# A change to a kernel

A Trainium2 kernel in raw Bass. Each change is traced through the code before it is run; then its result is given, and at the end why.

## The inputs

From the reference program:

~~~python
kernel_name = 'mk_flamingo_gated_d1_seqx_r4_15d10f'
~~~

The reference program's inputs, by name, type and shape:

~~~text
x: float32 [8, 100, 1024]
ctx_4096: float32 [8, 361, 1024]
g_xattn: float32 [1]
g_ffn: float32 [1]
L0_xattn_Wq: float32 [1024, 4096]
L0_xattn_Wk: float32 [1024, 1024]
L0_xattn_Wv: float32 [1024, 1024]
L0_xattn_Wo: float32 [4096, 1024]
L0_xattn_q_norm_w: float32 [128]
L0_xattn_k_norm_w: float32 [128]
L0_ffn_router_w: float32 [8, 1024]
L0_ffn_router_b: float32 [8]
L0_ffn_A: float32 [8, 16, 1024]
L0_ffn_Bm: float32 [8, 1024, 16]
~~~

## The kernel

This version passes the check below. Parts that the changes do not touch are left out, as marked.

~~~python
from contextlib import ExitStack
import numpy as np
import concourse.bass as bass
from concourse import mybir
F32 = mybir.dt.float32
F32R = mybir.dt.float32r
U32 = mybir.dt.uint32
ACT = mybir.ActivationFunctionType
ALU = mybir.AluOpType
AX = mybir.AxisListType
P = 128
B = 8
NQ = 100
# ... lines 14 to 17 left out
C = D // P
HD = 128
H = 32
G = 8
R = H // G
HALVES = 2
GH = G // HALVES
KT = 4
ROWS = [121, 120, 120, NQ]
OFF = [0, 121, 241, NC]
RMAX = max(ROWS)
QW = R * NQ
KW = GH * HD
STAGES = HALVES * B
TH = 2
TB = B // TH
TW = TB * NQ
E = 8
ER = 128
AE = ER + E
# ... lines 38 to 40 left out
def build(nc, x, ctxT, Wq, Wkv, Wo, AR, BmT, vecs, rows, out):
    with ExitStack() as ctx:
        def sem(name):
            return ctx.enter_context(nc.semaphore(name))
        def sb(stack, name, shape, dt=F32):
            return stack.enter_context(nc.sbuf_tensor(name, shape, dt))
        xnT_d = nc.dram_tensor("xnT_d", [B, P, C, NQ], F32).ap()
        q_d = nc.dram_tensor("q_d", [G, P, B, QW], F32).ap()
# ... lines 49 to 78 left out
        w_hi = sb(bst, "w_hi", [P, C, 2 * KW], F32R)
        w_lo = sb(bst, "w_lo", [P, C, 2 * KW], F32R)
# ... lines 81 to 83 left out
        with ExitStack() as a2:
# ... lines 85 to 89 left out
            qo = sb(a2, "qo", [P, B, R, NQ])
            sq = sb(a2, "sq", [P, TH, TW])
        with ExitStack() as b2:
# ... lines 93 to 99 stand in the diff
            k_n = sb(b2, "k_n", [P, KT, HD])
            kT_hi = sb(b2, "kT_hi", [P, NKE], F32R)
            kT_lo = sb(b2, "kT_lo", [P, NKE], F32R)
            v_hi = sb(b2, "v_hi", [P, KT, HD], F32R)
            v_lo = sb(b2, "v_lo", [P, KT, HD], F32R)
            pr = sb(b2, "pr", [P, 2, R, NK])
            pT_hi = sb(b2, "pT_hi", [P, KT, QW], F32R)
            pT_lo = sb(b2, "pT_lo", [P, KT, QW], F32R)
            ao = sb(b2, "ao", [P, 2, QW])
        with ExitStack() as c2:
# ... lines 110 to 128 left out
            hw = sb(c2, "hw", [P, ER])
            hwT = sb(c2, "hwT", [P, NQ])
# ... lines 131 to 148 stand in the diff
        tanh_done = sem("tanh_done")
        cffn_done = sem("cffn_done")
# ... lines 151 to 159 left out
        xt_lo_done = sem("xt_lo_done")
        xnT_stored = sem("xnT_stored")
# ... lines 162 to 169 left out
        ms_done = sem("ms_done")
        rqt_done = sem("rqt_done")
# ... lines 172 to 177 stand in the diff
        kv_hi_done = sem("kv_hi_done")
        kv_lo_done = sem("kv_lo_done")
        k_proj_done = sem("k_proj_done")
        v_proj_done = sem("v_proj_done")
        k_raw_done = sem("k_raw_done")
        ksq_done = sem("ksq_done")
        v_raw_done = sem("v_raw_done")
# ... lines 185 to 201 left out
        exp_done = sem("exp_done")
# ... lines 203 to 205 left out
        pT_hi_done = sem("pT_hi_done")
        pT_lo_done = sem("pT_lo_done")
        pv_done = sem("pv_done")
        ao_done = sem("ao_done")
        ao_stored = [sem("ao_stored0"), sem("ao_stored1")]
        wo_in = [sem("wo_in0"), sem("wo_in1")]
        wo_hi_done = sem("wo_hi_done")
        wo_lo_done = sem("wo_lo_done")
        wo_used = sem("wo_used")
# ... lines 215 to 243 left out
        def later(n, k):
            return not isinstance(n, int) or n >= k
# ... lines 246 to 256 left out
        def projects(s):
            return not isinstance(s, int) or s + 1 < STAGES
# ... lines 259 to 264 left out
        def wstage(c):
            flat = kv_raw[:].rearrange("p t k -> p (t k)")
            return flat[:, (c % 2) * 2 * KW:(c % 2 + 1) * 2 * KW]
# ... lines 268 to 270 left out
        def _(sp):
# ... lines 272 to 299 left out
            def load_kv(n, t):
                if later(n, 1):
                    sp.wait_ge(kv_lo_done, 4 * (n - 1) + t + 1)
                dst = kv_raw[:, t, 0:C * ROWS[t]]
                if t < KT - 1:
                    cols = slice(C * OFF[t], C * (OFF[t] + ROWS[t]))
                    src = ctxT[n % B, :, cols] if isinstance(n, int) else \
                        ctxT[bass.ds(n % B, 1), :, cols].rearrange("o p k -> p (o k)")
                else:
                    src = xnT_d[n % B].rearrange("p c k -> p (c k)") if isinstance(n, int) else \
                        xnT_d[bass.ds(n % B, 1)].rearrange("o p c k -> p (o c k)")
                sp.dma_start(dst, src).then_inc(kv_in[t], 16)
            sp.wait_ge(w_lo_done, C)
            sp.wait_ge(xnT_stored, 16 * B)
# ... lines 314 to 318 left out
            def load_q(s, j, half):
# ... lines 320 to 322 left out
                else:
                    sp.wait_ge(qo_stored, 16 * G)
                if isinstance(s, int):
                    src = q_d[half * GH + j, :, s % B]
                else:
                    src = q_d[half * GH + j, :, bass.ds(s - B * half, 1)].rearrange("p o q -> p (o q)")
                sp.dma_start(q_raw[:], src).then_inc(q_in, 16)
            def store_attn(s, j):
                u = 4 * s + j
                sp.wait_ge(ao_done, u + 1)
                dst = at_d[s, j] if isinstance(s, int) else at_d[bass.ds(s, 1), j].rearrange("o p q -> p (o q)")
                sp.dma_start(dst, ao[:, j % 2]).then_inc(ao_stored[j % 2], 16)
# ... lines 335 to 338 left out
            def chunk(th, nh, gp, k):
                m = 16 * th + 8 * nh + 2 * gp + k
                if later(m, 2):
                    sp.wait_ge(wo_lo_done, 2 * m - 2)
                if isinstance(gp, int):
                    g = 2 * gp + k
                    wsrc = Wo[nh, g]
                    asrc = at_g[g // GH, TB * th:TB * th + TB, g % GH].rearrange("b p q -> p b q")
                else:
# ... lines 348 to 372 stand in the diff
                    if j >= 1:
                        store_attn(s, j - 1)
# ... lines 375 to 382 stand in the diff
                sp.dma_start(xr[0:NQ, t % 2], x[t]).then_inc(xr_in[t % 2], 16)
# ... lines 384 to 399 stand in the diff
                t = c // 4
                chunk(1, c // G, c % G // 2, c % 2)
# ... lines 402 to 416 left out
        def _(pool):
# ... lines 418 to 438 left out
            def key_rms(n, par):
                for t in range(KT):
# ... lines 441 to 446 left out
                    pool.tensor_tensor(rk[:, par, t, :], msk[:, t, :], mhalf[:, 0:GH], ALU.pow).then_inc(rk_done, 1)
# ... lines 448 to 458 left out
        def _(pe):
            def three(o, lh, ll, rh, rl, start, stop):
                pe.matmul(o, lh, rh, start=start, stop=False)
                pe.matmul(o, lh, rl, start=False, stop=False)
                return pe.matmul(o, ll, rh, start=False, stop=stop)
            pe.wait_ge(pool_consts, 5)
            for b in range(B):
# ... lines 466 to 468 left out
                for c in range(C):
                    bank = ps[4 + 2 * (b % 2) + c // 4]
                    mm = pe.transpose(bank[:, (c % 4) * NQ:(c % 4 + 1) * NQ], xa[0:NQ, b, c * P:(c + 1) * P],
                                      ident[0:NQ, 0:NQ])
                mm.then_inc(xt_done, 1)
            def squares(h, th, i):
# ... lines 475 to 477 left out
                for b in range(TB):
                    mm = pe.matmul(ps[4 + i % 2][0:NQ, TB * th + b:TB * th + b + 1],
                                   sq[:, th, b * NQ:(b + 1) * NQ], ones[:], start=True, stop=True)
                mm.then_inc(ss_done, 1)
            def queries(g):
                for i in range(R):
                    h = 4 * g + i
                    pe.wait_ge(wq_lo_done, h + 1)
                    for th in range(TH):
                        if isinstance(g, int) and g == 0 and i == 0:
                            pe.wait_ge(xt_lo_done, TB * (th + 1))
# ... lines 489 to 491 left out
                        for c in range(C):
                            mm = three(o, wq_hi[:, i % 2, c], wq_lo[:, i % 2, c],
                                       xT_hi[:, c, th * TW:(th + 1) * TW], xT_lo[:, c, th * TW:(th + 1) * TW],
                                       c == 0, c == C - 1)
                        mm.then_inc(q_done, 1)
                        if th == 0 and later(h, 1):
                            squares(h - 1, 1, i + 1)
                        if th == 1:
                            squares(h, 0, i)
            queries(0)
# ... lines 502 to 507 stand in the diff
                if n == 0:
                    pe.wait_ge(kv_lo_done, v + 1)
                    if later(v, 1):
                        pe.wait_ge(ksq_done, v)
# ... lines 512 to 519 stand in the diff
                if n == 3:
                    mm.then_inc(k_proj_done, 1)
                if n == 7:
                    mm.then_inc(v_proj_done, 1)
            def turn_keys(u):
# ... lines 525 to 530 stand in the diff
                mm.then_inc(kt_done, 1)
            def scores(u, i, last=False):
                if i == 0:
# ... lines 534 to 556 stand in the diff
                pe.wait_ge(pT_lo_done, 4 * u + t + 1)
                if t == 0:
                    pe.wait_ge(v_lo_done, u + 1)
                    if later(u, 1):
                        pe.wait_ge(ao_done, u)
                r = ROWS[t]
                mm = three(ps[BPV][:, 0:QW], v_hi[0:r, t], v_lo[0:r, t], pT_hi[0:r, t], pT_lo[0:r, t],
                           t == 0, t == KT - 1)
                if t == KT - 1:
                    mm.then_inc(pv_done, 1)
            def slot(s, j, half, attend, project):
                u = 4 * s + j
                prev = attend and later(u, 1)
                par = (j + 1) % 2
                nhalf = 1 if isinstance(s, int) and s == B - 1 else half
# ... lines 572 to 586 stand in the diff
                    c_(0)
                if attend:
                    turn_keys(u)
                if prev:
                    turn_probs(u - 1, par, 0)
                if new_weights:
# ... lines 593 to 622 left out
            for j in range(KT):
                slot(-1, j, 0, False, True)
            pe.wait_ge(rq_done, H)
# ... lines 626 to 647 stand in the diff
                pe.wait_ge(oT_act, m)
            def turn_out(t):
                e, prev = experts_bank(t), bank_user(t)
                if t % TB == 0:
                    accumulators_free(t // TB + 1, 0)
# ... lines 653 to 655 left out
                for c in range(C):
                    mm = pe.transpose(ps[e + c // 4][0:NQ, (c % 4) * P:(c % 4 + 1) * P],
                                      oT[t // TB][:, c, (t % TB) * NQ:(t % TB + 1) * NQ], ident[:])
                mm.then_inc(t1_done, 1)
            def turn_y(t):
# ... lines 661 to 664 left out
                for c in range(C):
                    mm = pe.transpose(ps[e + 2 + c // 4][:, (c % 4) * NQ:(c % 4 + 1) * NQ],
                                      y[0:NQ, t % 2, c * P:(c + 1) * P], ident[0:NQ, 0:NQ])
                mm.then_inc(t2_done, 1)
            def low_rank(t):
# ... lines 670 to 673 left out
                for c in range(C):
                    mm = pe.matmul(ps[experts_bank(t)][0:NQ, 0:AE], yT[:, t % 2, c], ar[:, c],
                                   start=(c == 0), stop=(c == C - 1))
                mm.then_inc(ae_done, 1)
# ... lines 678 to 680 left out
            def up(t):
                pe.wait_ge(hwT_done, t + 1)
# ... lines 683 to 698 stand in the diff
                    accumulators_free(1, c // G)
                chunk(1, c // G, c % G // 2, c % 2, first=c % G == 0, last=c % G == G - 1,
                      between=(lambda: up(t - 1)) if c % 4 == 0 and t else None)
                (turn_out, turn_y, low_rank, turn_h)[c % 4](t)
            up(TB - 1)
            a, b = TB, TB + 1
# ... lines 705 to 725 left out
        def _(act):
            act.wait_ge(consts_in, 32)
            act.activation(gates_t[:], rowc[:, 0:2], ACT.Tanh).then_inc(tanh_done, 1)
            def wq_split(g, i):
# ... lines 730 to 733 left out
                act.activation(wq_hi[:, k], wq_raw[:, k], ACT.Copy).then_inc(wq_hi_done, 1)
            wq_split(0, 0)
            wq_split(0, 1)
            for b in range(B):
                act.wait_ge(xt_done, b + 1)
                for n in range(2):
                    ins = act.activation(xT_raw[:, b, 4 * n:4 * n + 4].rearrange("p c q -> p (c q)"),
                                         ps[4 + 2 * (b % 2) + n][:, 0:4 * NQ], ACT.Copy)
# ... lines 742 to 756 stand in the diff
                    for th in range(TH):
                        act.wait_ge(q_done, 2 * h + th + 1)
                        if later(h, 1):
                            act.wait_ge(ss_done, 2 * (h - 1) + th + 1)
                        act.activation(sq[:, th], ps[2 * (i % 2) + th][:, 0:TW], ACT.Square).then_inc(sq_done, 1)
# ... lines 762 to 769 stand in the diff
            queries(G - 1)
            def kv_split(n, t):
                w = 4 * n + t
                act.wait_ge(kv_in[t], 16 * (n + 1))
                if later(w, 4):
                    act.wait_ge(v_proj_done, w - 3)
                act.activation(kv_hi[:, t, :, 0:ROWS[t]], raw_tile(t), ACT.Copy).then_inc(kv_hi_done, 1)
# ... lines 777 to 779 left out
            def q_split(u):
                act.wait_ge(q_in, 16 * (u + 1))
                if later(u, 1):
                    act.wait_ge(s_done, 4 * u)
                act.activation(q_hi[:], q_raw[:], ACT.Copy).then_inc(q_hi_done, 1)
            def chunk_weights(th, nh, gp, k):
                m = 16 * th + 8 * nh + 2 * gp + k
# ... lines 787 to 795 stand in the diff
            def slot(s, j, par, half, attend, project):
                u, v = 4 * s + j, 4 * s + 4 + j
# ... lines 798 to 804 stand in the diff
                    if i == 0 and later(u, 2):
# ... lines 806 to 825 stand in the diff
                        p_split(0)
                        p_split(1)
                    exps(0)
                    if prev:
                        p_split(2)
                if project:
                    act.wait_ge(k_proj_done, v + 1)
                    if j == 0 and later(s, 1):
                        act.wait_ge(kn_done, 4 * s)
                    act.activation(k_raw[:, 1 - par, j], ps[BK][:, 0:KW], ACT.Copy).then_inc(k_raw_done, 1)
                    if later(v, 1):
                        act.wait_ge(ssk_done, v)
                    act.activation(ksq[:], ps[BK][:, 0:KW], ACT.Square, scale=float(HD) ** -0.5).then_inc(ksq_done, 1)
# ... lines 839 to 844 left out
                if prev:
                    act.wait_ge(pv_done, u)
                    if later(u, 3):
                        act.wait_ge(ao_stored[1 - j % 2], 16 * (2 * s + (-1, 0, 0, 1)[j]))
                    act.activation(ao[:, 1 - j % 2], ps[BPV][:, 0:QW], ACT.Copy).then_inc(ao_done, 1)
                if splits(s, j):
                    kv_split(s + 1 if j == 0 else s + 2, (j + 3) % 4)
                if attend:
                    act.wait_ge(v_raw_done, 4 * s + 4)
                    if prev:
                        act.wait_ge(pv_done, u)
# ... lines 856 to 863 stand in the diff
                        act.wait_ge(v_lo_done, 4 * s)
                    act.activation(v_raw[:, 1 - par, j], ps[BV][:, 0:KW], ACT.Copy).then_inc(v_raw_done, 1)
            for j in range(KT):
                slot(-1, j, 1, 0, False, True)
            q_split(0)
            stages(act, lambda s, par, half: [slot(s, j, par, half, True, projects(s)) for j in range(GH)])
# ... lines 870 to 879 stand in the diff
                    act.activation(oT[th][:, 4 * nh + n], ps[n][:, 0:TW], ACT.Copy).then_inc(oT_act, 1)
            def turned_y(t):
# ... lines 882 to 884 left out
                for n in range(2):
                    act.activation(yT[:, t % 2, 4 * n:4 * n + 4].rearrange("p c q -> p (c q)"), ps[experts_bank(t) + 2 + n][:, 0:4 * NQ],
                                   ACT.Copy).then_inc(yT_done, 1)
# ... lines 888 to 892 left out
            def turned_h(t):
                act.wait_ge(t3_done, t + 1)
# ... lines 895 to 908 stand in the diff
                    turned_h(t - 1)
                if n < 2 * G:
                    chunk_weights(1, n // G, n % G // 2, n % 2)
# ... lines 912 to 928 left out
        def _(dve):
# ... lines 930 to 934 left out
            def wq_split(k, h):
                dve.wait_ge(wq_hi_done, h + 1)
                dve.tensor_tensor(wq_lo[:, k], wq_raw[:, k], wq_hi[:, k], ALU.subtract).then_inc(wq_lo_done, 1)
# ... lines 938 to 947 left out
            def latent_split(b):
                dve.wait_ge(xt_hi_done, b + 1)
                dve.tensor_tensor(xT_lo[:, :, b * NQ:(b + 1) * NQ], xT_raw[:, b], xT_hi[:, :, b * NQ:(b + 1) * NQ],
                                  ALU.subtract).then_inc(xt_lo_done, 1)
            stats(0)
            for b in range(B):
# ... lines 954 to 957 left out
                dve.tensor_scalar(xa[0:NQ, b], xa[0:NQ, b], mv[0:NQ, b, 0:1], rstd[0:NQ, b, 1:2],
                                  ALU.subtract, ALU.mult).then_inc(xn_done, 1)
                if b == 1:
                    wq_split(0, 0)
                    wq_split(1, 1)
# ... lines 963 to 972 stand in the diff
                    dve.wait_ge(rqt_done, h - 3)
                dve.tensor_scalar(ms[0:NQ, i % R], ps[4 + i % 2][0:NQ, 0:B], 1.0 / HD, RMS_EPS,
                                  ALU.mult, ALU.add).then_inc(ms_done, 1)
            def keep_rms(h, i):
                dve.wait_ge(rqt_done, h + 1)
                dst = rq[0:NQ, h] if isinstance(h, int) else rq[0:NQ, bass.ds(h, 1)].rearrange("p o b -> p (o b)")
                dve.tensor_scalar(dst, rqt[0:NQ, i % R], 1.0, None, ALU.mult).then_inc(rq_done, 1)
            def queries(g):
                for i in range(R):
                    h = 4 * g + i
                    for th in range(TH):
# ... lines 984 to 991 left out
                        if th == 0 and later(h, 1):
                            mean_squares(h - 1, i + 3)
                        if th == 1 and later(h, 2):
                            keep_rms(h - 2, i + 2)
# ... lines 996 to 1003 stand in the diff
            queries(G - 1)
            mean_squares(H - 1, R - 1)
            keep_rms(H - 2, R - 2)
            def kv_split(w, t):
                dve.wait_ge(kv_hi_done, w + 1)
                dve.tensor_tensor(kv_lo[:, t, :, 0:ROWS[t]], raw_tile(t), kv_hi[:, t, :, 0:ROWS[t]],
                                  ALU.subtract).then_inc(kv_lo_done, 1)
# ... lines 1011 to 1013 left out
            def normalise_keys(s, j, par):
# ... lines 1015 to 1019 left out
                dve.tensor_tensor(k_n[:], k_raw[:, par, :, j * HD:(j + 1) * HD],
                                  rk[:, par, :, j:j + 1].to_broadcast([P, KT, HD]), ALU.mult).then_inc(kn_done, 1)
            def q_split(u):
                dve.wait_ge(q_hi_done, u + 1)
                dve.tensor_tensor(q_lo[:], q_raw[:], q_hi[:], ALU.subtract).then_inc(q_lo_done, 1)
            def query_scales(s, j, half):
                u = 4 * s + j
                if later(u, 1):
                    dve.wait_ge(exp_done, 4 * u)
# ... lines 1029 to 1031 left out
                if isinstance(s, int):
                    src = rq[0:NQ, h0:h0 + R, s % B]
                else:
                    src = rq[0:NQ, h0:h0 + R, bass.ds(s - B * half, 1)].rearrange("p h o -> p (h o)")
                dve.tensor_scalar(rqs[0:NQ], src, 1.0, None, ALU.mult).then_inc(rqs_done, 1)
                dve.tensor_scalar(nrq[0:NQ], src, -1.0, None, ALU.mult).then_inc(nrq_done, 1)
# ... lines 1038 to 1048 stand in the diff
            def slot(s, j, par, half, attend, project):
                u, v, w = 4 * s + j, 4 * s + 4 + j, 4 * s + 7 + j
# ... lines 1051 to 1058 stand in the diff
                    dve.tensor_reduce(mx[0:NQ, i:i + 1], ps[sbank(i, not project)][0:NQ, 0:NK], AX.X, ALU.max).then_inc(mx_done, 1)
                    if i == 0:
                        dve.wait_ge(nrq_done, u + 1)
                        dve.wait_ge(rqs_done, u + 1)
                    dve.wait_ge(mx_done, a + 1)
                    dve.tensor_tensor(nm[0:NQ, i:i + 1], mx[0:NQ, i:i + 1], nrq[0:NQ, i:i + 1], ALU.mult).then_inc(nm_done, 1)
                def scale(i):
                    a = 4 * u + i
                    dve.wait_ge(exp_done, a + 1)
                    dve.reciprocal(rr[0:NQ, i:i + 1], rs[0:NQ, i:i + 1]).then_inc(rr_done, 1)
# ... lines 1069 to 1090 stand in the diff
                    if j + 1 < GH:
                        normalise_keys(s, j + 1, par)
                    if prev:
                        p_split(1)
                    maxima(0)
# ... lines 1096 to 1101 left out
                if project:
                    dve.wait_ge(ksq_done, v + 1)
# ... lines 1104 to 1106 left out
                if attend and project:
# ... lines 1108 to 1113 left out
                    scale(3)
                if splits(s, j):
                    kv_split(w, (j + 3) % 4)
                if attend:
                    dve.wait_ge(v_hi_done, u + 1)
# ... lines 1119 to 1126 stand in the diff
            normalise_keys(0, 0, 0)
            stages(dve, lambda s, par, half: [slot(s, j, par, half, True, projects(s)) for j in range(GH)])
# ... lines 1129 to 1136 stand in the diff
                    dve.tensor_copy(oT[th][:, 4 * nh + n], ps[n][:, 0:TW]).then_inc(oT_dve, 1)
            def residual(t):
                dve.wait_ge(t1_done, t + 1)
# ... lines 1140 to 1149 left out
            def norm(t):
# ... lines 1151 to 1154 left out
                dve.tensor_scalar(y[0:NQ, t % 2], x1[0:NQ, t % 3], mv[0:NQ, t, 0:1], mv2[0:NQ, t, 1:2],
                                  ALU.subtract, ALU.mult).then_inc(y_done, 1)
# ... lines 1157 to 1188 left out
            def final(t):
# ... lines 1190 to 1193 left out
                    dve.wait_ge(x2_stored[t % 2], 16 * (t // 2))
                for n in range(2):
# ... lines 1196 to 1209 stand in the diff
                if c % 4 == 1:
                    residual(t)
                if c % 4 == 3:
                    route_top(t)
                if n < 2 * G:
# ... lines 1215 to 1269 left out
~~~

## The check

Each version is built for the chip and then run in the instruction-level simulator with its race detector on. The run must end, and the outputs must be finite and agree with the reference within bounds. A version can fail by a data race, a semaphore race, a deadlock, NaN or inf, wrong values, a read of memory that it has not written, or a refusal by the build. The simulator fills memory that was never written with NaN and refuses most reads of bytes that still belong to an earlier tile. The race detector takes semaphore waits and drains, with what follows from them, as order. Queue order serves between TensorE's matmuls and transposes, except in the row-tile case below; on another engine it does not order a compute instruction's write after an earlier compute instruction's read, whatever the distance. It also counts as data races, when nothing orders them, two engines on one PSUM bank and 32-partition quadrant, reads included; two matmuls from different row tiles of one tiling mode into one bank and quadrant; and two Pool instructions in which different Q7 cores both read or both write the same 16 partitions, the cores being counted from each operand's start partition. A wait on an engine's compute instruction covers its earlier compute instructions. Most reads of SBUF or PSUM bytes last written under another tensor's name are refused, padding included.

## Change 1, to the kernel above

~~~diff
--- before.py
+++ after.py
@@ -93,7 +93,7 @@
             k_raw = sb(b2, "k_raw", [P, 2, KT, KW])
             v_raw = sb(b2, "v_raw", [P, 2, KT, KW])
             ksq = sb(b2, "ksq", [P, KW])
-            w_raw = sb(b2, "w_raw", [P, 2, 2 * KW])
+            w_raw = sb(b2, "w_raw", [P, 4, KW])
             q_raw = sb(b2, "q_raw", [P, QW])
             q_hi = sb(b2, "q_hi", [P, QW], F32R)
             q_lo = sb(b2, "q_lo", [P, QW], F32R)
@@ -131,18 +131,25 @@
             x2 = sb(c2, "x2", [P, 2, D])
         bst.close()
         c1 = ctx.enter_context(ExitStack())
-        wo_raw = sb(c1, "wo_raw", [P, 2, R, 512])
-        at_raw = sb(c1, "at_raw", [P, 2, TB, QW])
         wo_hi = sb(c1, "wo_hi", [P, 2, R, 512], F32R)
         wo_lo = sb(c1, "wo_lo", [P, 2, R, 512], F32R)
         at_hi = sb(c1, "at_hi", [P, 2, TB, QW], F32R)
         at_lo = sb(c1, "at_lo", [P, 2, TB, QW], F32R)
+        at_raw1 = sb(c1, "at_raw1", [P, TB, QW])
+        gap = 2 * C * 2 * KW - 4 * R * 512 - 5 * TB * QW
+        sb(c1, "gap", [P, gap])
+        wo_raw0 = sb(c1, "wo_raw0", [P, R, 512])
+        at_raw0 = sb(c1, "at_raw0", [P, TB, QW])
+        wo_raw1 = sb(c1, "wo_raw1", [P, R, 512])
+        wo_raw, at_raw = (wo_raw0, wo_raw1), (at_raw0, at_raw1)
         oT1 = sb(c1, "oT1", [P, C, TW])
         oT = (oT0, oT1)
         ps = [ctx.enter_context(nc.psum_tensor(f"bank{i}", [P, 512], F32)) for i in range(8)]
         BK, BV, BS, BPT, BPV, BKT = 0, 1, (2, 3), (4, 5), 6, 7
         def sbank(i, last):
-            return (BS + (BK, BV))[i] if last else BS[i % 2]
+            return (BPT[0], BKT)[i % 2] if last else BS[i % 2]
+        def ptbank(t, last):
+            return BPT[1] if last else BPT[t % 2]
         consts_in = sem("consts_in")
         pool_consts = sem("pool_consts")
         wqk_done = sem("wqk_done")
@@ -172,6 +179,7 @@
         rq_done = sem("rq_done")
         pad_done = sem("pad_done")
         w_in = [sem("w_in0"), sem("w_in1")]
+        w2_in = [sem(f"w2_in{i}") for i in range(4)]
         w_hi_done = sem("w_hi_done")
         w_lo_done = sem("w_lo_done")
         kv_in = [sem(f"kv_in{t}") for t in range(KT)]
@@ -348,25 +356,33 @@
                     wsrc = Wo[nh, bass.ds(2 * gp + k, 1)].rearrange("o p i n -> p (o i) n")
                     asrc = at_g[bass.ds(gp // 2, 1), TB * th:TB * th + TB, bass.ds(gp % 2 * 2 + k, 1)]\
                         .rearrange("h b o p q -> p (h b o) q")
-                sp.dma_start(wo_raw[:, k], wsrc).then_inc(wo_in[k], 16)
-                sp.dma_start(at_raw[:, k], asrc).then_inc(wo_in[k], 16)
+                sp.dma_start(wo_raw[k][:], wsrc).then_inc(wo_in[k], 16)
+                sp.dma_start(at_raw[k][:], asrc).then_inc(wo_in[k], 16)
             def stage(s, par, half):
                 for j in range(GH):
                     if j == 0 and isinstance(s, int) and s == B - 1:
-                        for c in range(C):
-                            if c >= 2:
-                                sp.wait_ge(w_lo_done, C + c - 1)
-                            sp.dma_start(w_raw[:, c % 2], Wkv[1, :, c]).then_inc(w_in[c % 2], 16)
+                        for n in range(2 * C):
+                            if n >= 4:
+                                sp.wait_ge(w_lo_done, C + n - 3)
+                            cols = slice(n // C * KW, (n // C + 1) * KW)
+                            sp.dma_start(w_raw[:, n % 4], Wkv[1, :, n % C, cols]).then_inc(w2_in[n % 4], 16)
                     if splits(s, 1):
                         load_kv(s + 2, j)
-                    if isinstance(s, int) and s == STAGES - 1 and j == 0:
-                        sp.wait_ge(v_proj_done, 4 * STAGES)
+                    if isinstance(s, int) and s == STAGES - 2 and j == 1:
+                        sp.wait_ge(kv_lo_done, 4 * STAGES)
                         sp.wait_ge(ao_stored[0], 32 * (B + TB))
                         sp.wait_ge(ao_stored[1], 32 * (B + TB))
                         chunk(0, 0, 0, 0)
-                        chunk(0, 0, 0, 1)
                     if j + 1 < GH:
                         load_q(s, j + 1, half)
+                        if not projects(s):
+                            if j == 0:
+                                sp.wait_ge(v_proj_done, 4 * STAGES)
+                            chunk(0, 0, j, 1)
+                            chunk(0, 0, j + 1, 0)
+                    elif not projects(s):
+                        chunk(0, 0, j, 1)
+                        chunk(0, 1, 0, 0)
                     elif projects(s):
                         last_of_half = isinstance(s, int) and s == B - 1
                         load_q(s + 1, 0, 1 if last_of_half else half)
@@ -375,8 +391,7 @@
                     elif later(s, 1):
                         store_attn(s - 1, GH - 1)
             stages(sp, stage)
-            chunk(0, 0, 1, 0)
-            chunk(0, 0, 1, 1)
+            chunk(0, 1, 0, 1)
             sp.wait_ge(ao_done, 4 * STAGES)
             sp.dma_start(at_d[STAGES - 1, GH - 1], ao[:, 1]).then_inc(ao_stored[1], 16)
             def load_x(t):
@@ -384,16 +399,13 @@
             def store(t):
                 sp.wait_ge(x2_done, 2 * t + 2)
                 sp.dma_start(out[t], x2[0:NQ, t % 2]).then_inc(x2_stored[t % 2], 16)
-            with sp.Fori(2, G // 2) as gp:
-                chunk(0, 0, gp, 0)
-                chunk(0, 0, gp, 1)
             sp.wait_ge(ao_stored[0], 16 * 2 * STAGES)
             sp.wait_ge(ao_stored[1], 16 * 2 * STAGES)
             sp.dma_start(ar[:], AR).then_inc(ffn_in, 16)
             sp.dma_start(bm[:], BmT).then_inc(ffn_in, 16)
             load_x(0)
             load_x(1)
-            with sp.Fori(0, G // 2) as gp:
+            with sp.Fori(1, G // 2) as gp:
                 chunk(0, 1, gp, 0)
                 chunk(0, 1, gp, 1)
             for c in range(2 * G):
@@ -502,6 +514,22 @@
             with pe.Fori(1, G) as g:
                 queries(g)
             squares(H - 1, 1, R - 1)
+            def chunk_head(th, nh, gp, k, i, first=False, last=False):
+                m = 16 * th + 8 * nh + 2 * gp + k
+                if i == 0:
+                    pe.wait_ge(wo_lo_done, 2 * m + 2)
+                for n in range(4):
+                    mm = three(ps[n][:, 0:TW].rearrange("p (b q) -> p b q", b=TB),
+                               wo_hi[:, k, i, n * P:(n + 1) * P], wo_lo[:, k, i, n * P:(n + 1) * P],
+                               at_hi[:, k, :, i * NQ:(i + 1) * NQ], at_lo[:, k, :, i * NQ:(i + 1) * NQ],
+                               first and i == 0, last and i == R - 1)
+                if i == R - 1:
+                    mm.then_inc(wo_used, 1)
+            def chunk(th, nh, gp, k, first=False, last=False, between=None):
+                for i in range(R):
+                    chunk_head(th, nh, gp, k, i, first, last)
+                    if between and i == R // 2 - 1:
+                        between()
             def proj_chunk(s, j, half, n):
                 v = 4 * s + 4 + j
                 isv, cc = n // 4, 2 * (n % 4)
@@ -512,8 +540,8 @@
                 if n == 4 and later(v, 1):
                     pe.wait_ge(v_raw_done, v)
                 for c in (cc, cc + 1):
-                    if j == 0 and isv == 0:
-                        pe.wait_ge(w_lo_done, C * half + c + 1)
+                    if j == 0 and (half or not isv):
+                        pe.wait_ge(w_lo_done, C * (half + isv) + c + 1)
                     mm = three(ps[BV if isv else BK][:, 0:KW], kv_hi[:, j, c], kv_lo[:, j, c],
                                w_hi[:, c, isv * KW:(isv + 1) * KW], w_lo[:, c, isv * KW:(isv + 1) * KW],
                                c == 0, c == C - 1)
@@ -525,6 +553,8 @@
                 pe.wait_ge(kn_done, u + 1)
                 if later(u, 1):
                     pe.wait_ge(kT_lo_done, u)
+                if isinstance(u, int) and u > 4 * (STAGES - 1):
+                    pe.wait_ge(exp_done, 4 * u)
                 for t in range(KT):
                     r = ROWS[t] + (NKE - NK if t == KT - 1 else 0)
                     mm = pe.transpose(ps[BKT][:, OFF[t]:OFF[t] + r], k_n[0:r, t, :], ident[0:r, 0:r])
@@ -534,23 +564,20 @@
                     pe.wait_ge(kT_lo_done, u + 1)
                     pe.wait_ge(q_lo_done, u + 1)
                 a = 4 * u + i
-                if last and u > 4 * (STAGES - 1):
-                    pe.wait_ge(exp_done, a - 3)
-                elif last and i >= 2:
-                    pe.wait_ge(v_raw_done, u)
-                    pe.wait_ge(ksq_done, u)
-                elif later(a, 2):
+                if later(a, 2):
                     pe.wait_ge(exp_done, a - 1)
                 three(ps[sbank(i, last)][0:NQ, 0:NKE], q_hi[:, i * NQ:(i + 1) * NQ], q_lo[:, i * NQ:(i + 1) * NQ],
                       kT_hi[:], kT_lo[:], True, True).then_inc(s_done, 1)
-            def turn_probs(u, par, t):
+            def turn_probs(u, par, t, last=False):
                 if t == 0:
                     pe.wait_ge(p_done, 4 * u + 4)
                 a = 4 * u + t
-                if later(a, 2):
+                if last:
+                    pe.wait_ge(pT_lo_done, a)
+                elif later(a, 2):
                     pe.wait_ge(pT_lo_done, a - 1)
                 for i in range(R):
-                    mm = pe.transpose(ps[BPT[t % 2]][0:ROWS[t], i * NQ:(i + 1) * NQ],
+                    mm = pe.transpose(ps[ptbank(t, last)][0:ROWS[t], i * NQ:(i + 1) * NQ],
                                       pr[0:NQ, par, i, OFF[t]:OFF[t] + ROWS[t]], ident[0:NQ, 0:NQ])
                 mm.then_inc(pt_done, 1)
             def values(u, t):
@@ -572,15 +599,48 @@
                 def c_(n):
                     if project:
                         proj_chunk(s, j, nhalf, n)
+                if attend and not project and j == 0:
+                    turn_keys(u)
+                    turn_probs(u - 1, par, 0, True)
+                    scores(u, 0, True)
+                    values(u - 1, 0)
+                    scores(u, 1, True)
+                    pe.wait_ge(v_raw_done, 4 * STAGES)
+                    pe.wait_ge(ksq_done, 4 * STAGES)
+                    pe.wait_ge(exp_done, 4 * u)
+                    for i in range(R):
+                        chunk_head(0, 0, 0, 0, i, first=True)
+                        if i < 3:
+                            turn_probs(u - 1, par, i + 1, True)
+                        if i < 2:
+                            scores(u, i + 2, True)
+                            values(u - 1, i + 1)
+                    values(u - 1, 3)
+                    return
                 if attend and not project:
+                    def x_(n):
+                        chunk_head(0, 0, j - 1 + n // 4, 1 - n // 4, n % 4)
                     turn_keys(u)
-                    for i in range(R):
-                        scores(u, i, last=True)
-                    for t in range(KT + 1):
-                        if t < KT:
-                            turn_probs(u - 1, par, t)
-                        if t:
-                            values(u - 1, t - 1)
+                    turn_probs(u - 1, par, 0, True)
+                    x_(0)
+                    scores(u, 0, True)
+                    values(u - 1, 0)
+                    x_(1)
+                    scores(u, 1, True)
+                    turn_probs(u - 1, par, 1, True)
+                    x_(2)
+                    scores(u, 2, True)
+                    values(u - 1, 1)
+                    turn_probs(u - 1, par, 2, True)
+                    x_(3)
+                    scores(u, 3, True)
+                    values(u - 1, 2)
+                    turn_probs(u - 1, par, 3, True)
+                    x_(4)
+                    values(u - 1, 3)
+                    x_(5)
+                    x_(6)
+                    x_(7)
                     return
                 new_weights = isinstance(s, int) and s == B - 1 and j == 0
                 if not new_weights:
@@ -626,22 +686,9 @@
             stages(pe, lambda s, par, half: [slot(s, j, half, True, projects(s)) for j in range(GH)])
             last = 4 * STAGES - 1
             for t in range(KT):
-                turn_probs(last, 1, t)
-                if t:
-                    values(last, t - 1)
-            values(last, KT - 1)
-            def chunk(th, nh, gp, k, first=False, last=False, between=None):
-                m = 16 * th + 8 * nh + 2 * gp + k
-                pe.wait_ge(wo_lo_done, 2 * m + 2)
-                for i in range(R):
-                    for n in range(4):
-                        mm = three(ps[n][:, 0:TW].rearrange("p (b q) -> p b q", b=TB),
-                                   wo_hi[:, k, i, n * P:(n + 1) * P], wo_lo[:, k, i, n * P:(n + 1) * P],
-                                   at_hi[:, k, :, i * NQ:(i + 1) * NQ], at_lo[:, k, :, i * NQ:(i + 1) * NQ],
-                                   first and i == 0, last and i == R - 1)
-                    if between and i == R // 2 - 1:
-                        between()
-                mm.then_inc(wo_used, 1)
+                turn_probs(last, 1, t, True)
+                chunk_head(0, 0, 3, 1, t, last=True)
+                values(last, t)
             def accumulators_free(th, nh):
                 m = 2 * (2 * th + nh)
                 pe.wait_ge(oT_dve, m)
@@ -683,16 +730,14 @@
                 e = experts_bank(t) + 2
                 pe.matmul(ps[e][0:NQ, :], hwT[:], bm[:, 0:512], start=True, stop=True)
                 pe.matmul(ps[e + 1][0:NQ, :], hwT[:], bm[:, 512:1024], start=True, stop=True).then_inc(y2_done, 1)
-            for nh in range(2):
-                if nh:
-                    accumulators_free(0, nh)
-                chunk(0, nh, 0, 0, first=True)
-                chunk(0, nh, 0, 1)
-                with pe.Fori(1, G // 2 - 1) as gp:
-                    chunk(0, nh, gp, 0)
-                    chunk(0, nh, gp, 1)
-                chunk(0, nh, G // 2 - 1, 0)
-                chunk(0, nh, G // 2 - 1, 1, last=True)
+            accumulators_free(0, 1)
+            chunk(0, 1, 0, 0, first=True)
+            chunk(0, 1, 0, 1)
+            with pe.Fori(1, G // 2 - 1) as gp:
+                chunk(0, 1, gp, 0)
+                chunk(0, 1, gp, 1)
+            chunk(0, 1, G // 2 - 1, 0)
+            chunk(0, 1, G // 2 - 1, 1, last=True)
             for c in range(2 * G):
                 t = c // 4
                 if c % G == 0:
@@ -742,15 +787,19 @@
                 ins.then_inc(xt_raw_done, 1)
                 act.wait_ge(xt_raw_done, b + 1)
                 act.activation(xT_hi[:, :, b * NQ:(b + 1) * NQ], xT_raw[:, b], ACT.Copy).then_inc(xt_hi_done, 1)
-            def w_split(c, half):
-                act.wait_ge(w_in[c % 2], 16 * (C // 2 * half + c // 2 + 1))
-                if half == 0:
-                    if c == 0:
-                        act.wait_ge(xt_lo_done, B)
-                        act.wait_ge(xnT_stored, 16 * B)
-                elif c == 0:
+            def w_split(c):
+                act.wait_ge(w_in[c % 2], 16 * (c // 2 + 1))
+                if c == 0:
+                    act.wait_ge(xt_lo_done, B)
+                    act.wait_ge(xnT_stored, 16 * B)
+                act.activation(w_hi[:, c], wstage(c), ACT.Copy).then_inc(w_hi_done, 1)
+            def w2_split(n):
+                act.wait_ge(w2_in[n % 4], 16 * (n // 4 + 1))
+                if n == 0:
+                    act.wait_ge(k_proj_done, 4 * B)
+                if n == C:
                     act.wait_ge(v_proj_done, 4 * B)
-                act.activation(w_hi[:, c], wstage(c) if half == 0 else w_raw[:, c % 2], ACT.Copy).then_inc(w_hi_done, 1)
+                act.activation(w_hi[:, n % C, n // C * KW:(n // C + 1) * KW], w_raw[:, n % 4], ACT.Copy).then_inc(w_hi_done, 1)
             def queries(g):
                 for i in range(R):
                     h = 4 * g + i
@@ -762,8 +811,8 @@
                     if not isinstance(g, int) or h + 2 < H:
                         wq_split(g, i + 2)
                     if isinstance(g, int) and g == 0:
-                        w_split(2 * i, 0)
-                        w_split(2 * i + 1, 0)
+                        w_split(2 * i)
+                        w_split(2 * i + 1)
             queries(0)
             with act.Fori(1, G - 1) as g:
                 queries(g)
@@ -787,9 +836,9 @@
                 act.wait_ge(wo_in[k], 32 * (8 * th + 4 * nh + gp + 1))
                 if later(m, 2):
                     act.wait_ge(wo_used, m - 1)
-                act.activation(wo_hi[:, k], wo_raw[:, k], ACT.Copy).then_inc(wo_hi_done, 1)
+                act.activation(wo_hi[:, k], wo_raw[k][:], ACT.Copy).then_inc(wo_hi_done, 1)
             def chunk_heads(k):
-                act.activation(at_hi[:, k], at_raw[:, k], ACT.Copy).then_inc(wo_hi_done, 1)
+                act.activation(at_hi[:, k], at_raw[k][:], ACT.Copy).then_inc(wo_hi_done, 1)
             def chunk(th, nh, gp, k):
                 chunk_weights(th, nh, gp, k)
                 chunk_heads(k)
@@ -798,7 +847,7 @@
                 prev = attend and later(u, 1)
                 def p_split(t):
                     act.wait_ge(pt_done, 4 * (u - 1) + t + 1)
-                    act.activation(pT_hi[0:ROWS[t], t], ps[BPT[t % 2]][0:ROWS[t], 0:QW], ACT.Copy).then_inc(pT_hi_done, 1)
+                    act.activation(pT_hi[0:ROWS[t], t], ps[ptbank(t, not project)][0:ROWS[t], 0:QW], ACT.Copy).then_inc(pT_hi_done, 1)
                 def exps(i):
                     a = 4 * u + i
                     act.wait_ge(nm_done, a + 1)
@@ -806,20 +855,30 @@
                         act.wait_ge(pt_done, 4 * (u - 1))
                     act.activation(pr[0:NQ, j % 2, i], ps[sbank(i, not project)][0:NQ, 0:NK], ACT.Exp, bias=nm[0:NQ, i:i + 1],
                                    scale=rqs[0:NQ, i:i + 1], accum_out=rs[0:NQ, i:i + 1]).then_inc(exp_done, 1)
+                new_weights = isinstance(s, int) and s == B - 1 and j == 0
+                if new_weights:
+                    for n in range(4):
+                        w2_split(n)
                 if attend:
                     act.wait_ge(kt_done, u + 1)
                     act.activation(kT_hi[:], ps[BKT][:, 0:NKE], ACT.Copy).then_inc(kT_hi_done, 1)
-                if isinstance(s, int) and s == B - 1 and j == 0:
-                    for c in range(C):
-                        w_split(c, 1)
+                if new_weights:
+                    for n in range(4, 2 * C):
+                        w2_split(n)
                 if attend and not project:
-                    exps(0)
+                    p_split(0)
+                    if j == 0:
+                        exps(0)
+                        act.wait_ge(v_proj_done, 4 * STAGES)
+                    chunk_weights(0, 0, j, 0)
+                    if j:
+                        exps(0)
+                    chunk_heads(0)
                     exps(1)
+                    p_split(1)
                     exps(2)
-                    p_split(0)
+                    p_split(2)
                     exps(3)
-                    p_split(1)
-                    p_split(2)
                     p_split(3)
                 if attend and project:
                     if prev:
@@ -856,8 +915,8 @@
                     act.activation(v_hi[:], v_raw[:, par, :, j * HD:(j + 1) * HD], ACT.Copy).then_inc(v_hi_done, 1)
                     if j + 1 < GH or projects(s):
                         q_split(u + 1)
-                if attend and not project and 1 <= j < 3:
-                    chunk(0, 0, 0, j - 1)
+                if attend and not project:
+                    chunk(0, 0, j, 1)
                 if project:
                     act.wait_ge(v_proj_done, v + 1)
                     if j == 0 and later(s, 1):
@@ -870,10 +929,11 @@
             last = 4 * STAGES - 1
             for t in range(KT):
                 act.wait_ge(pt_done, 4 * last + t + 1)
-                act.activation(pT_hi[0:ROWS[t], t], ps[BPT[t % 2]][0:ROWS[t], 0:QW], ACT.Copy).then_inc(pT_hi_done, 1)
-            act.wait_ge(pv_done, last + 1)
-            act.wait_ge(ao_stored[1], 16 * (2 * STAGES - 1))
-            act.activation(ao[:, 1], ps[BPV][:, 0:QW], ACT.Copy).then_inc(ao_done, 1)
+                act.activation(pT_hi[0:ROWS[t], t], ps[ptbank(t, True)][0:ROWS[t], 0:QW], ACT.Copy).then_inc(pT_hi_done, 1)
+                if t == 0:
+                    chunk_weights(0, 1, 0, 0)
+                if t == 1:
+                    chunk_heads(0)
             def accumulators(th, nh):
                 act.wait_ge(wo_used, 16 * th + 8 * nh + 8)
                 for n in (2, 3):
@@ -895,14 +955,16 @@
                 if t >= 1:
                     act.wait_ge(y2_done, t)
                 act.activation(hwT[:], ps[experts_bank(t) + 1][:, 0:NQ], ACT.Copy).then_inc(hwT_done, 1)
-            for nh in range(2):
-                with act.Fori(1, G // 2) as gp:
-                    chunk(0, nh, gp, 0)
-                    chunk(0, nh, gp, 1)
-                chunk(nh, 1 - nh, 0, 0)
-                accumulators(0, nh)
-                if nh == 0:
-                    chunk(0, 1, 0, 1)
+            accumulators(0, 0)
+            act.wait_ge(pv_done, last + 1)
+            act.wait_ge(ao_stored[1], 16 * (2 * STAGES - 1))
+            act.activation(ao[:, 1], ps[BPV][:, 0:QW], ACT.Copy).then_inc(ao_done, 1)
+            chunk(0, 1, 0, 1)
+            with act.Fori(1, G // 2) as gp:
+                chunk(0, 1, gp, 0)
+                chunk(0, 1, gp, 1)
+            chunk(1, 0, 0, 0)
+            accumulators(0, 1)
             for c in range(2 * G):
                 t, n = c // 4, c + 1
                 if c % 4 == 0 and t:
@@ -963,10 +1025,13 @@
                 if b >= 1:
                     latent_split(b - 1)
             latent_split(B - 1)
-            def w_split(c, half):
-                dve.wait_ge(w_hi_done, C * half + c + 1)
-                src = wstage(c) if half == 0 else w_raw[:, c % 2]
-                dve.tensor_tensor(w_lo[:, c], src, w_hi[:, c], ALU.subtract).then_inc(w_lo_done, 1)
+            def w_split(c):
+                dve.wait_ge(w_hi_done, c + 1)
+                dve.tensor_tensor(w_lo[:, c], wstage(c), w_hi[:, c], ALU.subtract).then_inc(w_lo_done, 1)
+            def w2_split(n):
+                dve.wait_ge(w_hi_done, C + n + 1)
+                cols = slice(n // C * KW, (n // C + 1) * KW)
+                dve.tensor_tensor(w_lo[:, n % C, cols], w_raw[:, n % 4], w_hi[:, n % C, cols], ALU.subtract).then_inc(w_lo_done, 1)
             def mean_squares(h, i):
                 dve.wait_ge(ss_done, 2 * h + 2)
                 if later(h, 4):
@@ -996,8 +1061,8 @@
                     if not isinstance(g, int) or h + 2 < H:
                         wq_split(i % 2, h + 2)
                     if isinstance(g, int) and g == 0:
-                        w_split(2 * i, 0)
-                        w_split(2 * i + 1, 0)
+                        w_split(2 * i)
+                        w_split(2 * i + 1)
             queries(0)
             with dve.Fori(1, G - 1) as g:
                 queries(g)
@@ -1038,11 +1103,11 @@
             def chunk_weights(th, nh, gp, k):
                 m = 16 * th + 8 * nh + 2 * gp + k
                 dve.wait_ge(wo_hi_done, 2 * m + 1)
-                dve.tensor_tensor(wo_lo[:, k], wo_raw[:, k], wo_hi[:, k], ALU.subtract).then_inc(wo_lo_done, 1)
+                dve.tensor_tensor(wo_lo[:, k], wo_raw[k][:], wo_hi[:, k], ALU.subtract).then_inc(wo_lo_done, 1)
             def chunk_heads(th, nh, gp, k):
                 m = 16 * th + 8 * nh + 2 * gp + k
                 dve.wait_ge(wo_hi_done, 2 * m + 2)
-                dve.tensor_tensor(at_lo[:, k], at_raw[:, k], at_hi[:, k], ALU.subtract).then_inc(wo_lo_done, 1)
+                dve.tensor_tensor(at_lo[:, k], at_raw[k][:], at_hi[:, k], ALU.subtract).then_inc(wo_lo_done, 1)
             def chunk(th, nh, gp, k):
                 chunk_weights(th, nh, gp, k)
                 chunk_heads(th, nh, gp, k)
@@ -1051,8 +1116,8 @@
                 prev = attend and later(u, 1)
                 def p_split(t):
                     dve.wait_ge(pT_hi_done, 4 * (u - 1) + t + 1)
-                    dve.tensor_tensor(pT_lo[0:ROWS[t], t], ps[BPT[t % 2]][0:ROWS[t], 0:QW], pT_hi[0:ROWS[t], t],
-                                      ALU.subtract).then_inc(pT_lo_done, 1)
+                    dve.tensor_tensor(pT_lo[0:ROWS[t], t], ps[ptbank(t, not project)][0:ROWS[t], 0:QW],
+                                      pT_hi[0:ROWS[t], t], ALU.subtract).then_inc(pT_lo_done, 1)
                 def maxima(i):
                     a = 4 * u + i
                     dve.wait_ge(s_done, a + 1)
@@ -1069,22 +1134,37 @@
                     dve.wait_ge(rr_done, a + 1)
                     dve.tensor_scalar(pr[0:NQ, j % 2, i], pr[0:NQ, j % 2, i], rr[0:NQ, i:i + 1], None,
                                       ALU.mult).then_inc(p_done, 1)
+                new_weights = isinstance(s, int) and s == B - 1 and j == 0
+                if new_weights:
+                    for n in range(4):
+                        w2_split(n)
                 if attend:
                     query_scales(s, j, half)
                     dve.wait_ge(kT_hi_done, u + 1)
                     dve.tensor_tensor(kT_lo[:], ps[BKT][:, 0:NKE], kT_hi[:], ALU.subtract).then_inc(kT_lo_done, 1)
-                if isinstance(s, int) and s == B - 1 and j == 0:
-                    for c in range(C):
-                        w_split(c, 1)
+                if new_weights:
+                    for n in range(4, 2 * C):
+                        w2_split(n)
                 if attend and not project:
-                    for i in range(R):
-                        maxima(i)
+                    p_split(0)
+                    if j == 0:
+                        maxima(0)
+                    chunk_weights(0, 0, j, 0)
+                    if j:
+                        maxima(0)
+                    chunk_heads(0, 0, j, 0)
                     if j + 1 < GH:
                         normalise_keys(s, j + 1, par)
-                    for t in range(KT):
-                        p_split(t)
-                    for i in range(R):
-                        scale(i)
+                    maxima(1)
+                    p_split(1)
+                    scale(0)
+                    maxima(2)
+                    p_split(2)
+                    scale(1)
+                    maxima(3)
+                    p_split(3)
+                    scale(2)
+                    scale(3)
                 if attend and project:
                     if prev:
                         p_split(0)
@@ -1119,8 +1199,8 @@
                     dve.tensor_tensor(v_lo[:], v_raw[:, par, :, j * HD:(j + 1) * HD], v_hi[:], ALU.subtract).then_inc(v_lo_done, 1)
                     if j + 1 < GH or projects(s):
                         q_split(u + 1)
-                if attend and not project and 1 <= j < 3:
-                    chunk(0, 0, 0, j - 1)
+                if attend and not project:
+                    chunk(0, 0, j, 1)
             for j in range(KT):
                 slot(-1, j, 1, 0, False, True)
             q_split(0)
@@ -1129,8 +1209,12 @@
             last = 4 * STAGES - 1
             for t in range(KT):
                 dve.wait_ge(pT_hi_done, 4 * last + t + 1)
-                dve.tensor_tensor(pT_lo[0:ROWS[t], t], ps[BPT[t % 2]][0:ROWS[t], 0:QW], pT_hi[0:ROWS[t], t],
+                dve.tensor_tensor(pT_lo[0:ROWS[t], t], ps[ptbank(t, True)][0:ROWS[t], 0:QW], pT_hi[0:ROWS[t], t],
                                   ALU.subtract).then_inc(pT_lo_done, 1)
+                if t == 0:
+                    chunk_weights(0, 1, 0, 0)
+                if t == 1:
+                    chunk_heads(0, 1, 0, 0)
             def accumulators(th, nh):
                 dve.wait_ge(wo_used, 16 * th + 8 * nh + 8)
                 for n in (0, 1):
@@ -1196,14 +1280,13 @@
                     dve.scalar_tensor_tensor(out=x2[0:NQ, t % 2, n * 512:(n + 1) * 512], in0=ps[experts_bank(t) + 2 + n][0:NQ, :],
                                              scalar=cffn[0:NQ], in1=x1[0:NQ, t % 3, n * 512:(n + 1) * 512],
                                              op0=ALU.mult, op1=ALU.add).then_inc(x2_done, 1)
-            for nh in range(2):
-                with dve.Fori(1, G // 2) as gp:
-                    chunk(0, nh, gp, 0)
-                    chunk(0, nh, gp, 1)
-                chunk(nh, 1 - nh, 0, 0)
-                accumulators(0, nh)
-                if nh == 0:
-                    chunk(0, 1, 0, 1)
+            accumulators(0, 0)
+            chunk(0, 1, 0, 1)
+            with dve.Fori(1, G // 2) as gp:
+                chunk(0, 1, gp, 0)
+                chunk(0, 1, gp, 1)
+            chunk(1, 0, 0, 0)
+            accumulators(0, 1)
             for c in range(2 * G):
                 t, n = c // 4, c + 1
                 where = (1, n // G, n % G // 2, n % 2)
~~~

### Trace

1. Hunks in order.
- w_raw becomes [P,4,KW], the same 2048 words.
- c1 is reordered: wo_hi, wo_lo, at_hi, at_lo, at_raw1, gap, wo_raw0, at_raw0, wo_raw1, oT1.
- sbank(last) uses banks 4 and 7; ptbank(last) uses bank 5.
- Semaphores w2_in[0..3] are added.
- SP: 16 half-column weight loads at stage 7, chunk m=0 at (14,1), chunks 1 to 8 inside stage 15, m=9 after it.
- PE: chunk_head and chunk move up; V weight waits, turn_keys, scores and turn_probs waits change; stage-15 slots, the tail and the th=0 loop are rewritten.
- ACT and DVE: w2_split, reordered stage-15 slots, tail with m=8, accumulators(0,0) moved up.

2. Layout. C=8, KW=512, R=4, TB=4, QW=400. `gap = 2 * C * 2 * KW - 4 * R * 512 - 5 * TB * QW` is 16384-8192-8000 = 192 words. wo_hi 4096, wo_lo 4096, at_hi 3200, at_lo 3200, at_raw1 1600 and the gap make 16384, exactly w_hi plus w_lo. wo_raw0 plus at_raw0 is 3648 words. kv_raw rows hold C*RMAX=968 words, so four tiles are 3872 words. The order of lines 81 to 83 is left out; the formula fits kv_raw coming next. wo_raw1 then runs to 5696, past kv_raw's end. The c1 total grows by 192 words.

3. Can the early DMA of m=0 hit live bytes? At (14,1) SP does `sp.wait_ge(kv_lo_done, 4 * STAGES)`, that is 64. kv_lo_done follows both reads of raw_tile, and load_kv(16) cannot exist, so kv_raw is dead. Could it hang? The last split, (15,3), stands in slot (14,0), its load was issued in stage 13, and q for slot (14,0) is already loaded. The ACT wait before it needs store (13,1), issued at (13,2). `stages` is left out, but stage 14 has to be a Python int, since no split to stage 16 may occur. The DRAM source of the chunks m=0 to 7 together needs stages 0-3 and 8-11; ao_stored 384 means 24 stores of each parity, stages 0 to 11. Can later stores meet that count? ACT waits for the store two before when it refills ao, so stores of one parity complete one at a time.

4. wo_raw1 and at_raw1 cover kv_hi and w_lo. SP waits `v_proj_done, 4 * STAGES` before chunk m=1. PE's reads are covered, and DVE's reads of kv_hi through kv_lo_done. ACT waits the same value before writing wo_hi, and DVE writes wo_lo only after wo_hi_done.

5. New weights at (7,0). n=0..3 load freely; n=4 waits w_lo_done 9, the DVE split of n=0; n=15 waits 20, the split of n=11. Each slot n%4 is free then, and its own semaphore has no second DMA in flight. ACT waits k_proj_done 32 at n=0 and v_proj_done 32 at n=8; both complete with the projections of slot (6,3). No wait inside the 16 splits depends on PE work of slot (7,0). PE waits `C * (half + isv) + c + 1`: K 9..16, V 17..24, matching the order in which DVE raises w_lo_done. For half 0, V has no wait, but the K matmuls earlier on the queue waited for full-width splits.

6. PSUM at slot (15,0), u=60. turn_probs(59,0) goes to bank 5 and waits pT_lo_done 236, so every reader of banks 4 and 5 for u=58 is done; it precedes scores(60,0) into bank 4. Is bank 7 safe for scores(60,1)? `kT_lo_done, u + 1` was waited at i=0, which follows both ACT's and DVE's reads of the keys. Before banks 0-3 are written PE waits v_raw_done 64, ksq_done 64 and exp_done 240. Those close BV, BK and the old score banks. For u=61, turn_keys waits exp_done 244, covering the scores in bank 7; DVE's maxima reads precede through nm_done.

7. Liveness of slot (15,0). PE: turn_keys, probs 0, scores 0, values 0, scores 1, then wo_lo_done 2. DVE reaches that after p_split(0) and maxima(0), both already fed. ACT: p_split(0), exps(0), weights, heads, with wo_in[0]=32 from (14,1). Head 0, probs 1 (pT_lo 237), scores 2 (exp 241), values 1 (pT_lo 238) follow. DVE runs maxima(1), p_split(1), scale(0), maxima(2), p_split(2), scale(1), maxima(3), p_split(3); each operand is issued by PE before PE needs the answer. Scores 3 needs exp 242, from exps(1).

8. Slot (15,1). x_(0) is m=1 and needs wo_lo_done 4, raised by the chunk at the end of slot 0. ACT's weights for m=2 need wo_used 1, from slot 0, and wo_in[0]=64. DVE's heads need wo_hi_done 6; ACT reaches it after exps(0), which needs maxima(0), standing before DVE's heads. x_(4) is m=2, needing 6. Scores 2 and 3 wait exp 245 and 246. The ACT order p_split(1), exps(2), p_split(2), exps(3) agrees with PE's. Slots 2 and 3 repeat it with m=3..6.

9. SP in stage 15. m=2 waits wo_lo 2; then store (14,3). (15,1) waits 4 and 6, (15,2) 8 and 10, (15,3) 12 and 14, then m=9 waits 16. Does a store stuck behind a chunk starve ACT? Slot (15,3) needs 31 even stores, (15,0) included; that store follows wo_lo 6, reached in slot 1. The final ao needs store (15,1), after wo_lo 10, reached in slot 2. load_q(15,3) also follows store (15,0), and is wanted only at the end of slot 2. No cycle appears.

10. Tail. PE alternates probs(63,t), head t of m=7, values(63,t). wo_lo_done 16 comes from the end of slot 3. ACT's weights for m=8 wait wo_used 7, the x_(7) of slot 3, and wo_in[0]=160, the fifth chunk of k=0. DVE's heads follow p_split(1), as on ACT, and probs 2 waits pT_lo 254, already raised by then. wo_used reaches 8 at head 3.

11. accumulators(0,0) now runs on wo_used 8, before values(63,3) and the last ao copy. It reads banks 0-3, separate from banks 5 and 6. It writes oT0, whose declaration is left out. If oT0 overlaid v_hi, pT or ao in b2 it would race; over k_raw or v_raw it would not, because values(63,0) waited v_lo_done 64 before head 1. No printed line shows a clash.

12. Accumulation flags. The start flag falls only on head 0 of m=0; the stop on head 3 of m=7. The PSUM page of the Trainium skill says a first matmul clears bits only in its own bank, and the interleaved groups sit in banks 4 to 7. Accumulators_free(0,1) waits 2 on both oT counts before the next start.

13. Same-engine rewrites. rr[i] of u+1: DVE's earlier read raised p_done, waited by turn_probs before scores, whose s_done and exp_done come back. mx follows the same chain through nm_done and exp_done. pr parity is guarded by pt_done 4(u-1). Bank 6, read by the last ao copy, is reused only after chunk m=9, which ACT issues after that copy and PE waits for through wo_lo_done. Banks 4 and 7 are closed by p_done 256, bank 5 by pT_lo_done 256.

14. Weighing. Every traced wait has its increment and every aliased buffer that is visible has its closing line. The riskiest new access is the DMA into wo_raw0 at (14,1), closed by `sp.wait_ge(kv_lo_done, 4 * STAGES)`; the unseen places of oT0 and kv_raw are what remains in doubt. The forecast is a pass, with a data race as the runner-up.

Verdict before the run: it passes the check (chance of passing: 79 in 100).

### Result

The version passed the check.

## Why change 1 passed

A near version failed with a data race:

~~~text
RaceCondition: Single-core race (core 0)
WRITE(wo_raw0) without proper synchronization with prior op READ(w_lo) which is PE instruction #7263, but this WRITE is only synchronized with PE instructions through #7252. The current op is SDMA packets on HWDGE queue of SP (qSPDynamicHW) engines 0,1,2,3,4,5,6,7,8,9,10,11,12,13,14,15 (#260 on engine 0).
Prior Instruction I-5143 :  PE Matmult out=[dt.float32@bank1_set:[[512, 128], [1, 512]]] in=[dt.float32r@w_lo_set+7680:[[8192, 128], [1, 512]], dt.float32r@kv_hi_set+896:[[4096, 128], [1, 128]]] start_tensor_calc=False stop_tensor_calc=False tile_size=(128, 128) tile_position=(0, 0) 
[cut]
~~~

From that version to this one:

~~~diff
--- before.py
+++ after.py
@@ -137,4 +137,6 @@
         at_lo = sb(c1, "at_lo", [P, 2, TB, QW], F32R)
         at_raw1 = sb(c1, "at_raw1", [P, TB, QW])
+        gap = 2 * C * 2 * KW - 4 * R * 512 - 5 * TB * QW
+        sb(c1, "gap", [P, gap])
         wo_raw0 = sb(c1, "wo_raw0", [P, R, 512])
         at_raw0 = sb(c1, "at_raw0", [P, TB, QW])
~~~

The riskiest access is the early DMA into `wo_raw0` for the first chunk, issued at stage 14, j = 1. Its waits are `sp.wait_ge(kv_lo_done, 4 * STAGES)` and the two on `ao_stored`. They free `kv_raw` and order the DRAM source, but none of them waits for PE's last projection matmuls, which still read `w_hi` and `w_lo`. So `wo_raw0` must start past `w_lo`. The `gap` line does that: 4096+4096+3200+3200+1600 = 16192 words, plus 192, is 16384, the size of `w_hi` plus `w_lo`.

The near version lacks those two lines. There `wo_raw0` starts at word 16192, which is word 8000 of `w_lo`, and covers its last 192 words. The message names that pair: WRITE(wo_raw0) against a PE read at `w_lo_set+7680` of 512 words (7680 to 8191), the V half of c = 7. The write was synchronized with PE only through #7252, and the read is #7263.

`wo_raw1` and `at_raw1` come after `sp.wait_ge(v_proj_done, 4 * STAGES)`, so `at_raw1` may lie on `w_lo`.

The deciding rule is the check's, shown by the message: a DMA write needs order from semaphore waits or drains after an earlier engine read of the same bytes.

The trace in hindsight. The forecast was right. Step 2 decided it, by adding the sizes to exactly 16384; for the bytes written, step 3 then needed only `kv_raw` to be dead. One sentence is false, in step 5, and it does not change the outcome. Step 14 credits the access to the `kv_lo_done` wait alone; that wait does not order PE's reads of `w_lo`, so it suffices only with step 2's gap. Step 5 says that no wait inside the 16 splits depends on PE work of slot (7,0); ACT's `kt_done` wait between n = 3 and n = 4 does. It cannot hang, because PE's `turn_keys`, which raises it, comes ahead of the new-weight matmuls. Steps 2, 3, 4 and 11 rested partly on left-out lines (what follows `w_lo`, `stages`, the place of `oT0`). The pass settles those doubts for the simulator; the chip is not run.

To carry over. When a change loads a buffer earlier over memory that closed tensors held, sum the offsets in words and check that the load's own waits cover the last reader of every old tensor it overlaps, a tail of a neighbouring one included.
